# A change to a kernel

A Trainium2 kernel in raw Bass. Each change is traced through the code before it is run; then its result is given, and at the end why.

## The inputs

From the reference program:

~~~python
kernel_name = 'mk_vit_tower_postln_d1_tok_img768_r4_7d75a7'
~~~

The reference program's inputs, by name, type and shape:

~~~text
x: float32 [64, 3, 224, 224]
L0_tok_cls_token: float32 [1, 1, 192]
L0_tok_W: float32 [192, 6912]
L0_tok_b: float32 [192]
L0_attn_W_attn: float32 [192, 576]
L0_attn_b_attn: float32 [576]
L0_attn_W_proj: float32 [192, 192]
L0_attn_b_proj: float32 [192]
L0_ffn_ln1_g: float32 [192]
L0_ffn_ln1_b: float32 [192]
L0_ffn_qkv_w: float32 [576, 192]
L0_ffn_proj_w: float32 [192, 192]
L0_ffn_proj_b: float32 [192]
L0_ffn_ln2_g: float32 [192]
L0_ffn_ln2_b: float32 [192]
L0_ffn_gate_w: float32 [8, 192]
L0_ffn_gate_b: float32 [8]
L0_ffn_w1: float32 [8, 768, 192]
L0_ffn_b1: float32 [8, 768]
L0_ffn_w2: float32 [8, 192, 768]
L0_ffn_b2: float32 [8, 192]
~~~

## The kernel

This version passes the check below. Parts that the changes do not touch are left out, as marked.

~~~python
from contextlib import ExitStack
import numpy as np
import concourse.bass as bass
from concourse import mybir
F32 = mybir.dt.float32
I32 = mybir.dt.int32
ALU = mybir.AluOpType
ACT = mybir.ActivationFunctionType
AX_X = mybir.AxisListType.X
P = 128
BATCH, CHANNELS, SIDE = 64, 3, 224
IMGS = BATCH * CHANNELS
# ... lines 13 to 26 left out
EPS = 1e-5
# ... lines 28 to 38 left out
EXPERTS, HIDDEN, TOPK = 8, 768, 2
HT = HIDDEN // P
REST = DIM - P
W1_COLS = HIDDEN + HIDDEN // 2 + HT
TT = -(-TOKENS // P)
TPAD = TT * P
TC = 3 * P
NC = TT // 3
MT = TOKENS * TOPK // P + EXPERTS - 1
SHARE_T = TT - 1
TAIL = TOKENS - SHARE_T * P
def constants():
# ... lines 51 to 94 left out
    return {"dft": dft, "rank_row": np.ascontiguousarray(rank_row), "swaps": swaps, "rank": rank, "causal": causal, "spread": spread, "own_v": own_v, "identity": np.eye(P, dtype=np.float32),
# ... lines 96 to 99 left out
            "before": (n[:, None] < n[None, :]).astype(np.float32), "all_ones": np.ones((P, P), np.float32),
            "spare_row": (TOPK * TPAD + np.arange(MT * P, dtype=np.int32)).reshape(P, MT),
            "row_number": (np.arange(TOPK)[None, :, None] * TPAD + np.arange(TT)[None, None, :] * P
# ... lines 103 to 136 left out
def spectrum(nc, ctx, sem, xh, table, dft_in, power, w_tok, wt, wt_in, load_constants):
    sb = lambda name, shape, dt=F32: ctx.enter_context(nc.sbuf_tensor(name, shape, dt))
# ... lines 139 to 260 left out
    def program_scalar(act):
# ... lines 262 to 275 left out
        def root(g, j):
# ... lines 277 to 279 left out
            act.activation(out.rearrange("p u k s i -> p (u s) i k"), ss[:, j % SS_RING], ACT.Sqrt
# ... lines 281 to 328 left out
def tokens_of_rings(nc, ctx, sem, rank_row, swaps, index_in, a, table, raw, wt, wt_in, x_all, spare, W, xT, spectrum_done):
    ps = W["psum"]
    sb = lambda name, shape, dt=F32: ctx.enter_context(nc.sbuf_tensor(name, shape, dt))
# ... lines 332 to 335 left out
    in_normed = W["normed"].rearrange("p t e -> p (t e)")
# ... lines 337 to 368 left out
    def program_sync(sp):
        spectrum_done(sp)
        for dst, src in ((ring_pos[:, :, :], a["ring_pos"]), (b_tok[:, :], a["b_tok"].to_broadcast([P, DIM])),
                         (cls[:, :], a["cls"].to_broadcast([BATCH, DIM])),
                         (cls_pos[:, :], a["cls_pos"].to_broadcast([BATCH, DIM]))):
# ... lines 374 to 378 left out
        ones = a["all_ones"].rearrange("(h p) n -> h (p n)", h=2)[:, 0:xT.shape[2]]
# ... lines 380 to 387 left out
    def program_pool(pool):
        pool.wait_ge(index_in, 32)
        spectrum_done(pool)
        def patch_ends():
            for t in range(PATCHES):
                for e in range(2):
                    pool.indirect_dma_start(
                        out=ends(t)[:, e, :], out_offset=None, in_=table[0:RECORDS, :],
                        in_offset=bass.IndirectOffsetOnAxis(
                            ap=rank_row[:, 2 * STEPS + 2 * t + e, None], axis=0)).then_inc(ends_in[t], 16)
        def step(n, j):
# ... lines 399 to 404 left out
            for half in range(2):
                pool.indirect_dma_start(
                    out=rows[:, j % RING, half, :], out_offset=None,
                    in_=table[0:RECORDS if j < PLAIN else ROWS, :],
                    in_offset=bass.IndirectOffsetOnAxis(ap=rank_row[:, 2 * j + half, None], axis=0)
# ... lines 410 to 412 left out
    def by_position(buf, first, count):
        return buf[0:KH, :, 0:TOKENS].rearrange("p h (b s) -> p h s b", s=SEQ)[:, :, bass.ds(first, count), :]
    def lanes_at(first, count):
        return xT[0:KH].rearrange("p h (b s) -> p h s b", s=LANE)[:, :, bass.ds(first, count), :]
    def program_tensor(pe):
        pe.wait_ge(wt_in, 16 * CHANNELS)
        def turn(b, j):
            if isinstance(b, int) and b == 0:
                pe.wait_ge(W["in"], W["in_n"])
                pe.wait_ge(cls_set, 2)
                source, rows_of = cls, BATCH
            else:
                pe.wait_ge(tok_out, b)
                pe.wait_ge(batch_set, b)
                source, rows_of = tok[:, b - 1, :], P
            for h in range(2):
                last = pe.transpose(ps[0:KH, 2, h * P:h * P + rows_of], source[:, h * KH:(h + 1) * KH],
                                    W["identity"][0:rows_of, 0:rows_of])
            last.then_inc(turned, 1)
        def project(b, j):
            pe.wait_ge(batch_set, b + 1)
            at_least(pe, q_out, b)
            at_least(pe, k_out, 2 * b)
            n = BATCH if isinstance(b, int) and b == 0 else P
            for t in range(4):
                for h in range(2):
                    last = pe.matmul(ps[0:KH, 3 + t // 2, t % 2 * P:t % 2 * P + n], W["wqk"][0:KH + h, h, t * KH:(t + 1) * KH],
                                     batchT[0:KH + h, j % 2, h, 0:n], start=(h == 0), stop=(h == 1))
            last.then_inc(batch_mm, 1)
        def step(n, j, pair):
            q, chunk = j // CHUNKS, j % CHUNKS
            if q == 0 and chunk == CLS_TURN_AT:
                turn(0, 0)
            if q >= 1 and chunk == TURN_AT:
                turn(pair, q)
            if chunk == PROJECT_AT:
                project(pair, q)
            if chunk == 0:
                at_least(pe, tok_out, pair - 1)
            pe.wait_ge(points_done, n + 1)
            for c in range(CHANNELS):
                for s in range(2):
                    last = pe.matmul(ps[:, q % 2, 0:DIM],
                                     points[:, j % SWAPPED, c, s].rearrange("p h b -> p (h b)"), wt[:, c, s, chunk, :],
                                     start=(chunk == 0 and c == 0 and s == 0),
                                     stop=(chunk == CHUNKS - 1 and c == CHANNELS - 1 and s == 1))
            last.then_inc(points_used, 1)
# ... lines 460 to 466 stand in the diff
                act.wait_ge(W["in"], W["in_n"])
            cls_batch = isinstance(b, int) and b == 0
            first, count = (0, 1) if cls_batch else (2 * b - 1, 2)
            n = count * BATCH
            act.wait_ge(turned, b + 1)
            part = ps[0:KH, 2, 0:2 * P].rearrange("p (h n) -> p h n", h=2)[:, :, 0:n]
            act.activation(lanes_at(first, count), part.rearrange("p h (s b) -> p h s b", b=BATCH), ACT.Copy)
            at_least(act, batch_mm, b)
            act.activation(batchT[0:KH, j % 2, :, 0:n], part, ACT.Copy).then_inc(batch_set, 1)
        def batch_q(b, j):
            cls_batch = isinstance(b, int) and b == 0
            first, count = (0, 1) if cls_batch else (2 * b - 1, 2)
            n = count * BATCH
            act.wait_ge(batch_mm, b + 1)
            part = ps[0:KH, 3, 0:2 * P].rearrange("p (h n) -> p h n", h=2)[:, :, 0:n]
            act.activation(by_position(q_all, first, count), part.rearrange("p h (s b) -> p h s b", b=BATCH), ACT.Copy
                           ).then_inc(q_out, 1)
        def scale_ends(t):
            act.wait_ge(ends_in[t], 32)
            at_least(act, patch_done, 2 * (t - 1))
            for e in range(2):
                act.activation(ends_scaled[:, t % 2, e, :].rearrange("p (c b) -> p c b", c=CHANNELS),
                               ends(t)[:, e, :].rearrange("p (c s b) -> p c s b", c=CHANNELS, s=2)[:, :, 1, :],
                               ACT.Identity, scale=swaps[:, 0, 2 * STEPS + 2 * t + e, None]).then_inc(ends_scaled_done, 1)
        def step(n, j, pair):
            if isinstance(n, int) and j == PATCH_AT:
                for t in range(PATCHES):
                    scale_ends(t)
            act.wait_ge(gathered[j % RING], n // RING * 32 + 32)
            at_least(act, points_done, n - SCALED + 1)
            for half in range(2):
                last = act.activation(scaled[:, j % SCALED, half, :].rearrange("p (c s b) -> p c s b", c=CHANNELS, s=2),
                                      rows[:, j % RING, half, :].rearrange("p (c s b) -> p c s b", c=CHANNELS, s=2
                                                                           )[:, :, ::-1, :], ACT.Identity,
                                      scale=swaps[:, 0, bass.ds(2 * n + half, 1)])
            last.then_inc(scaled_done, 1)
            q, chunk = j // CHUNKS, j % CHUNKS
            if chunk == COPY_AT:
                batch_copies(pair, q)
            if chunk == Q_AT:
                batch_q(pair, q)
        act.wait_ge(index_in, 32)
        by_pairs(act, step)
        batch_copies(PAIRS, PAIRS)
        batch_q(PAIRS, PAIRS)
    def program_vector(dve):
# ... lines 513 to 517 left out
        dve.tensor_tensor(ring_pos[:, :, :], ring_pos[:, :, :], b_tok[:, None, :].to_broadcast([P, BINS // 2, DIM]),
                          ALU.add).then_inc(adds_set, 1)
        dve.wait_ge(adds_set, 1)
        def finish(q, j):
            dve.wait_ge(points_used, (q + 1) * CHUNKS)
            dve.tensor_tensor(tok[:, bass.ds(q, 1), :], ps[:, j % 2, None, 0:DIM], ring_pos[:, bass.ds(q, 1), :], ALU.add
                              ).then_inc(tok_out, 1)
        def batch_k(b, h):
            cls_batch = isinstance(b, int) and b == 0
            first, count = (0, 1) if cls_batch else (2 * b - 1, 2)
            n = count * BATCH
            dve.wait_ge(batch_mm, b + 1)
            part = ps[0:KH, 4, h * P:h * P + n].rearrange("p (s b) -> p s b", b=BATCH)
            dve.tensor_tensor(by_position(k_own[:, h], first, count),
                              part[:, None, :, :].to_broadcast([KH, HPH, count, BATCH]),
                              W["own"][:, :, None, None].to_broadcast([KH, HPH, count, BATCH]), ALU.mult).then_inc(k_out, 1)
        def join_ends(t):
            at_least(dve, patch_stored[t % 2], t // 2 * 16)
            for e in range(2):
                dve.wait_ge(ends_scaled_done, 2 * t + e + 1)
                dve.scalar_tensor_tensor(
                    out=patch[:, t % 2, :, e, :],
                    in0=ends(t)[:, e, :].rearrange("p (c s b) -> p c s b", c=CHANNELS, s=2)[:, :, 0, :],
                    scalar=swaps[:, 1, 2 * STEPS + 2 * t + e, None],
                    in1=ends_scaled[:, t % 2, e, :].rearrange("p (c b) -> p c b", c=CHANNELS),
                    op0=ALU.mult, op1=ALU.add).then_inc(patch_done, 1)
        def step(n, j, pair):
            if isinstance(n, int) and j == PATCH_AT:
                for t in range(PATCHES):
                    join_ends(t)
            dve.wait_ge(scaled_done, n + 1)
            at_least(dve, points_used, n - SWAPPED + 1)
            for half in range(2):
                kept = rows[:, j % RING, half, :].rearrange("p (d b) -> p d b", b=BATCH)
                other = scaled[:, j % SCALED, half, :].rearrange("p (d b) -> p d b", b=BATCH)
                last = dve.scalar_tensor_tensor(out=points[:, j % SWAPPED].rearrange("p c s h b -> p (c s) h b")[:, :, half, :],
                                                in0=kept, scalar=swaps[:, 1, bass.ds(2 * n + half, 1)], in1=other,
                                                op0=ALU.mult, op1=ALU.add)
            last.then_inc(points_done, 1)
            q, chunk = j // CHUNKS, j % CHUNKS
            if q >= 1 and chunk == FINISH_AT:
                finish(pair - 1, q - 1)
            for h in range(2):
                if chunk == K_AT + h:
                    batch_k(pair, h)
        by_pairs(dve, step)
        finish(PAIRS - 1, PAIRS - 1)
        for h in range(2):
            batch_k(PAIRS, h)
    def done(eng):
        eng.wait_ge(cls_stored, 16)
# ... lines 569 to 574 stand in the diff
    def begin(self, item):
        self.base, self.n = item * self.per, 0
    def did(self, ins):
        self.n += 1
        return ins.then_inc(self.sem, 1)
    def wait(self):
        self.eng.wait_ge(self.sem, self.base + self.n)
    def end(self):
        assert self.n == self.per, self.n
def attention_buffers(sb, space):
    sizes = [AUNITS // 2 * UI * DIM, 2 * 2 * DIM, 4 * 2 * HEADS * SEQ, 2 * LANES * P, 2 * 2 * DIM]
    at = [sum(sizes[:n]) for n in range(6)]
    v_half = lambda buf: buf.rearrange("p (u r g e) -> p u r g e", u=AUNITS // 2, g=2, r=LANES)
    return {
        "v_own": [v_half(space[0:HS, at[0]:at[1]]), v_half(sb("v_own", [HS, sizes[0]])[:])],
        "v": space[:, at[1]:at[2]].rearrange("p (r n) -> p r n", r=2),
        "s": space[:, at[2]:at[3]].rearrange("p (r h t) -> p r h t", r=4, t=SEQ),
        "pT": space[0:HS, at[3]:at[4]].rearrange("p (r n) -> p r n", r=2),
        "o": space[:, at[4]:at[5]].rearrange("p (r h d) -> p r h d", r=2, d=HEAD),
        "mx": sb("mx", [P, AUNITS, 2 * HEADS]),
        "rs": sb("rs", [P, AUNITS, 2 * HEADS]),
        "st": sb("st", [P, TT, 6]),
        "mv": sb("mv", [P, TT, 2]),
        "st_next": sb("st_next", [P, TT, 6]),
        "mv_next": sb("mv_next", [P, TT, 2]),
    }
def inverse_root(pool, W, var, sem, done_before):
    pool.tensor_scalar(var, var, EPS, None, ALU.add).then_inc(sem, 1)
    pool.wait_ge(sem, done_before + 1)
    pool.tensor_tensor(var, var, W["minus_half"][:, :, None].to_broadcast([P, var.shape[1], 1]), ALU.pow
                       ).then_inc(sem, 1)
def statistics(dve, c, x, st, mv, sem):
    for t in range(c * 3, c * 3 + 3):
        last = dve.bn_stats(st[:, t, :], x[:, t, :])
    last.then_inc(sem, 1)
    dve.wait_ge(sem, 2 * c + 1)
    for t in range(c * 3, c * 3 + 3):
        last = dve.bn_aggr(mv[:, t, :], st[:, t, :])
    last.then_inc(sem, 1)
def normalise(dve, c, x, mv, out, powed, sem):
    dve.wait_ge(powed, 2 * (c + 1))
    for t in range(c * 3, c * 3 + 3):
        last = dve.tensor_scalar(out[:, t, :], x[:, t, :], mv[:, t, 0:1], mv[:, t, 1:2], ALU.subtract, ALU.mult)
    last.then_inc(sem, 1)
def attention(sem, name, W, B, layer, raw, x_all, ready):
    S = lambda n: sem(f"{name}_{n}")
    psum = W["psum"]
    xT, q, k_own, v_own, v, s, mx, rs = W["xT"], W["q"], W["k_own"], B["v_own"], B["v"], B["s"], B["mx"], B["rs"]
    pT, o, st, mv = B["pT"], B["o"], B["st"], B["mv"]
    L1 = layer == 1
    xin = W["normed"] if L1 else x_all
# ... lines 626 to 629 left out
    raw_in = [S(f"raw_in{c}") for c in range(NC)] if not L1 else None
    x_tr, xT_done, qk_mm, q_act, k_dve = [S(n) if L1 else None for n in ("x_tr", "xT", "qk_mm", "q_act", "k_dve")]
    v_mm, v_out, own_mm, v_done = S("v_mm"), S("v_out"), S("own_mm"), S("v_done")
    t_tr, tT_done, twice = [S(n) if L1 else None for n in ("t_tr", "tT", "twice")]
    stat0, pow0 = [S(n) if not L1 else None for n in ("stat0", "pow0")]
    xin_done = W["xin_done"]
    sc_mm, maxed, less, exped, summed = S("sc"), S("maxed"), S("less"), S("exp"), S("sum")
    p_tr, pT_done, av, o_done, o_tr, oT_done = S("p_tr"), S("pT"), S("av"), S("o"), S("o_tr"), S("oT")
    proj, z_done, stat1, pow1, normed = S("proj"), S("z"), S("stat1"), S("pow1"), S("normed")
    lanes = xT[0:KH].rearrange("p h (b s) -> p h b s", s=LANE)
    def images_of(c):
        first, last = [min(BATCH, n * TC // SEQ) for n in (c, c + 1)]
        return first, BATCH if c == NC - 1 else last
# ... lines 643 to 651 left out
    def qk_complete(eng):
        if L1:
            eng.wait_ge(q_act, NC * 2)
            eng.wait_ge(k_dve, NC * 2)
# ... lines 656 to 672 left out
    def program_sync(sp):
        if not L1:
            ready(sp)
            for c in range(NC):
# ... lines 677 to 679 left out
            sp.dma_start(x_all[0:TAIL, TT - 1, :], raw[SHARE_T * P:TOKENS, :]).then_inc(raw_in[NC - 1], 16)
# ... lines 681 to 684 left out
    def program_pool(pool):
        pool.wait_ge(W["in"], W["in_n"])
        pool.wait_ge(W["fills_set"], 2)
        for c in range(NC if L1 else NC + 1):
            if c < NC:
                pool.wait_ge(stat1, 2 * (c + 1))
                inverse_root(pool, W, mv[:, c * 3:c * 3 + 3, 1:2], pow1, 2 * c)
            if not L1 and c >= 1:
                pool.wait_ge(stat0, 2 * c)
                inverse_root(pool, W, B["mv_next"][:, c * 3 - 3:c * 3, 1:2], pow0, 2 * (c - 1))
# ... lines 695 to 698 left out
    def program_tensor(pe):
        pe.wait_ge(W["in"], W["in_n"])
        def x_transposes(c):
            pe.wait_ge(xin_done, c + 1)
            for h in range(2):
                at_least(pe, xT_done, 2 * c - 1 + h if c else 0)
                for i in range(3):
                    last = pe.transpose(psum[0:KH, X_BANK + h, i * P:(i + 1) * P], xin[:, c * 3 + i, h * KH:(h + 1) * KH],
                                        W["identity"])
# ... lines 708 to 720 left out
        def project_v(u):
            if L1:
                pe.wait_ge(xT_done, 2 * min(NC, -(-(u + 1) * UT // TC)))
# ... lines 724 to 752 left out
        def p_transposes(u):
            pe.wait_ge(exped, u + 1)
            at_least(pe, pT_done, u)
            for n in range(LANES):
                last = pe.transpose(psum[0:HS, TURN_BANK, n * P:(n + 1) * P],
                                    s[:, u % 4, n * HPH:(n + 1) * HPH, :].rearrange("p h t -> p (h t)"), W["identity"])
# ... lines 759 to 771 left out
        def o_transposes(u):
# ... lines 773 to 775 left out
            for n in range(LANES):
                last = pe.transpose(psum[0:KH, BACK_BANK, n * P:(n + 1) * P],
                                    o[:, u % 2, n * HPH:(n + 1) * HPH, :].rearrange("p h d -> p (h d)"), W["identity"])
# ... lines 779 to 789 left out
        def t_transposes(c):
            pe.wait_ge(normed, c + 1)
            at_least(pe, tT_done, 2 * c)
            for h in range(2):
                for i in range(3):
                    last = pe.transpose(psum[0:KH, h, i * P:(i + 1) * P],
                                        W["normed"][:, c * 3 + i, h * KH:(h + 1) * KH], W["identity"])
# ... lines 797 to 816 left out
        if L1:
# ... lines 818 to 820 left out
            for c in range(NC + 1):
                if c < NC:
# ... lines 823 to 825 left out
    def program_scalar(act):
        act.wait_ge(W["in"], W["in_n"])
        def copy_xT(c):
            for h in range(2):
                act.wait_ge(x_tr, 2 * c + h + 1)
                for at, img, count, pos, n in lane_parts(c):
                    last = act.activation(lanes[:, h, img:img + count, pos:pos + n],
                                          psum[0:KH, X_BANK + h, at:at + count * n].rearrange("p (b s) -> p b s", s=n),
                                          ACT.Identity, scale=W["g1"][:, h:h + 1], bias=W["b1"][:, h:h + 1])
# ... lines 835 to 868 left out
        if L1:
            for c in range(NC):
                act.wait_ge(t_tr, c + 1)
                for h in range(2):
                    act.activation(W["tT"][:, h, c * TC:(c + 1) * TC], psum[0:KH, h, 0:TC], ACT.Identity,
                                   scale=W["g2"][:, h:h + 1], bias=W["b2"][:, h:h + 1]).then_inc(tT_done, 1)
    def program_vector(dve):
        dve.wait_ge(W["in"], W["in_n"])
        def place_k(c):
            first, last_img = images_of(c)
            n = (last_img - first) * SEQ
            for h in range(2):
                dve.wait_ge(qk_mm, c * 4 + 3 + h)
                dve.tensor_tensor(k_own[:, h, :, first * SEQ:last_img * SEQ],
                                  psum[0:KH, QK_BANK[2 + h], None, 0:n].to_broadcast([KH, HPH, n]),
                                  W["own"][:, :, None].to_broadcast([KH, HPH, n]), ALU.mult).then_inc(k_dve, 1)
        if L1:
            for c in range(NC):
                place_k(c)
        marks = 1 if L1 else 2
        def mask_and_max(u):
# ... lines 890 to 892 left out
            if not L1:
                dve.tensor_tensor(s[:, u % 4], scores, W["causal"][:, None, :].to_broadcast([P, 2 * HEADS, SEQ]), ALU.add
# ... lines 895 to 899 left out
            dve.tensor_tensor(s[:, u % 4], scores, mx[:, u, :, None].to_broadcast([P, 2 * HEADS, SEQ]), ALU.subtract
                              ).then_inc(less, 1)
        def sums(u):
# ... lines 903 to 905 left out
            dve.reciprocal(rs[:, u, :], rs[:, u, :]).then_inc(summed, 1)
        def share_out(u):
# ... lines 908 to 910 left out
            dve.tensor_tensor(o[:, u % 2], psum[:, VALUE_BANK, 0:2 * DIM].rearrange("p (h d) -> p h d", d=HEAD),
                              rs[:, u, :, None].to_broadcast([P, 2 * HEADS, HEAD]), ALU.mult).then_inc(o_done, 1)
        def place_v(u):
            dve.wait_ge(own_mm, u + 1)
            for r in range(0, LANES, 2):
                last = dve.tensor_tensor(v_own[u // (G // 2)][:, u % (G // 2), r:r + 2],
                                         psum[0:HS, OWN_BANK + r:OWN_BANK + r + 2, 0:2 * DIM].rearrange(
                                             "p r (g e) -> p r g e", g=2),
                                         W["own_v"][:, None, None, :].to_broadcast([HS, 2, 2, DIM]), ALU.mult)
            last.then_inc(v_done, 1)
        by_units([(1, mask_and_max), (2, sums), (1, place_v), (3, share_out)])
        for c in range(NC + 1 if L1 else NC + 2):
            if c < NC:
                if not L1:
                    dve.wait_ge(raw_in[c], 32 if c == NC - 1 else 16)
# ... lines 926 to 930 left out
                statistics(dve, c, z, st, mv, stat1)
            if 1 <= c <= NC:
                normalise(dve, c - 1, z, mv, W["normed"] if L1 else x_all, pow1, normed)
                if not L1:
                    dve.wait_ge(normed, c)
                    statistics(dve, c - 1, x_all, B["st_next"], B["mv_next"], stat0)
            if not L1 and c >= 2:
                normalise(dve, c - 2, x_all, B["mv_next"], W["normed"], pow0, xin_done)
        dve.wait_ge(normed, NC)
    def done(eng):
        eng.wait_ge(normed, NC)
        if L1:
            eng.wait_ge(tT_done, 2 * NC)
            eng.wait_ge(twice, NC)
    return program_sync, program_pool, program_tensor, program_scalar, program_vector, done
def experts(nc, ctx, sem, W, x_all, xs, marks, results, out, attention_done):
    sb = lambda n, shape, dt=F32: ctx.enter_context(nc.sbuf_tensor(f"moe_{n}", shape, dt))
    S = lambda n: sem(f"moe_{n}")
    w1, normed = W["w1_buf"], W["normed"]
    w2 = W["w2_buf"]
    rowin = sb("rowin", [P, 4, 2 * P])
    rowT = sb("rowT", [P, 2, 2, P])
    w1_now = sb("w1_now", [P, 2, W1_COLS])
    hT = W["z"].rearrange("p t e -> p (t e)")[:, 0:2 * HIDDEN].rearrange("p (r n) -> p r n", r=2)
    y = sb("y", [P, 4, DIM])
    back = W["back"]
    logits = sb("logits", [P, TT, EXPERTS])
    top = sb("top", [P, TT, 8])
    topi = sb("topi", [P, TT, 8], mybir.dt.uint32)
    topf = sb("topf", [P, TT, TOPK])
    e21 = sb("e21", [P, TT])
    den = sb("den", [P, TT])
    share = sb("share", [P, TT, TOPK])
    pick = sb("pick", [P, TOPK, TT, EXPERTS])
    cw = sb("cw", [P, TT, EXPERTS])
    cwT = sb("cwT", [EXPERTS, TPAD])
    both = sb("both", [P, TT + 1, EXPERTS])
    count = sb("count", [P, EXPERTS])
    over = sb("over", [P, EXPERTS, TT])
    tiles = sb("tiles", [P, EXPERTS])
    upto = sb("upto", [P, EXPERTS, EXPERTS])
    end = sb("end", [P, EXPERTS])
    start = sb("start", [P, EXPERTS])
    place = sb("place", [P, TT, EXPERTS])
    picked = sb("picked", [P, TOPK, TT, EXPERTS])
    slot_f = sb("slot_f", [P, TOPK, TT])
    slot = sb("slot", [P, TOPK, TT], I32)
    in_tiles, mark_f = [sb(n, [P, TOPK, TT]) for n in ("in_tiles", "mark_f")]
    reached = sb("reached", [P, TOPK, TT, MT])
    mark_at = sb("mark_at", [P, TOPK, TT], I32)
    past = sb("past", [1, MT, EXPERTS])
    tile_f = sb("tile_f", [1, MT])
# ... lines 983 to 988 stand in the diff
    sent, row_in, x_tr, rowT_done, w1_set, h_mm, g_done, y_mm, y_done = (
        S("sent"), [S(f"row_in{i}") for i in range(4)], S("x_tr"), S("rowT"), S("w1_set"), S("h_mm"), S("g_done"),
        S("y_mm"), S("y"))
    mark = sb("mark", [P, TOPK, TT], I32)
    mark_now = sb("mark_now", [P, MT], I32)
    y_sent = [S(f"y_sent{i}") for i in range(4)]
    marked, mark_set, mark_in, placed = S("marked"), S("mark_set"), S("mark_in"), S("placed")
    back_in = [S(f"back_in{c}") for c in range(NC)]
# ... lines 997 to 1002 stand in the diff
    def tile_rows(t):
        return P if t < SHARE_T else TAIL
    def by_tiles(eng, parts):
        lags = max(lag for lag, _ in parts)
        def step(n, j):
            for lag, f in parts:
                if not isinstance(n, int) or lag <= n < MT + lag:
                    f(n - lag, (j - lag) % U)
        first = 2 * U
        pipeline(eng, step, first, [(first, MT, U)], MT + lags)
    def expert_of(i, engine):
        return nc.values_load(tile_expert[0:1, bass.ds(i, 1)], engines=[engine], min_val=0, max_val=EXPERTS - 1,
                              skip_runtime_bounds_check_because="the table is clamped to the last expert")
    def program_sync(sp):
        attention_done(sp)
        for e in range(0, EXPERTS, 2):
# ... lines 1019 to 1025 stand in the diff
            sp.dma_start(rowin[:, j, DIM:2 * P], xs[bass.ds(i * P, P), P:DIM]).then_inc(row_in[j], 16)
        for i in range(8):
            load(i, i % 4)
        sp.wait_ge(marked, 16 * TOPK * TT)
        sp.dma_start(mark_now[:, :], marks.rearrange("(p i) c -> p (i c)", p=P)).then_inc(mark_in, 16)
        for i in range(8, MT):
            load(i, i % 4)
        for j in range(4):
            sp.wait_ge(y_sent[j], 16 * (MT // 4))
        for c in range(NC):
            full = min((c + 1) * 3, SHARE_T)
            for k in range(TOPK):
                at = k * TPAD
                sp.dma_start(back[:, c * 3:full, k, :],
                             results[at + c * TC:at + full * P, :].rearrange("(t p) e -> p t e", p=P)).then_inc(back_in[c], 16)
                if c == NC - 1:
                    sp.dma_start(back[0:TAIL, SHARE_T, k, :], results[at + SHARE_T * P:at + TOKENS, :]).then_inc(back_in[c], 16)
        flat = out.rearrange("b s e -> (b s) e")
        for c in range(NC):
            sp.wait_ge(final, c + 1)
            full = min((c + 1) * 3, SHARE_T)
            sp.dma_start(flat[c * TC:full * P, :].rearrange("(t p) e -> p t e", p=P), normed[:, c * 3:full, :]
                         ).then_inc(out_done, 16)
        sp.dma_start(flat[SHARE_T * P:TOKENS, :], normed[0:TAIL, SHARE_T, :]).then_inc(out_done, 16)
        sp.wait_ge(out_done, 16 * (NC + 1))
    def program_pool(pool):
        pool.wait_ge(W["xs_set"], 16)
        pool.wait_ge(slot_done, 1)
        for t in range(TT):
# ... lines 1055 to 1061 stand in the diff
        for t in range(TT):
            for k in range(TOPK):
                n = tile_rows(t)
                pool.indirect_dma_start(out=marks, out_offset=bass.IndirectOffsetOnAxis(ap=mark_at[0:n, k, t, None], axis=0),
                                        in_=mark[0:n, k, t, None], in_offset=None).then_inc(marked, 16)
        pool.wait_ge(mark_in, 16)
        for i in range(MT):
# ... lines 1069 to 1077 stand in the diff
        pe.wait_ge(counted, 1)
        pe.matmul(psum[:, 1, 0:(TT + 1) * EXPERTS], W["before"], both[:, :, :].rearrange("p t e -> p (t e)"),
                  start=True, stop=False)
        for ahead in range(TT):
            later = TT - ahead
            last = pe.matmul(psum[:, 1, (ahead + 1) * EXPERTS:(TT + 1) * EXPERTS].rearrange("p (t e) -> p t e", t=later),
                             W["all_ones"], both[:, ahead, None, :].to_broadcast([P, later, EXPERTS]),
                             start=False, stop=(ahead == TT - 1))
        last.then_inc(route_mm, 1)
        pe.wait_ge(cw_set, 1)
        for t in range(TT):
            last = pe.transpose(psum[0:EXPERTS, 3 + t // 4, t % 4 * P:(t % 4 + 1) * P], cw[:, t, :], W["identity"])
        last.then_inc(cw_tr, 1)
        for t in range(TT):
            if t == 0:
                pe.wait_ge(cwT_done, 3)
            at_least(pe, biased, t - 1)
            pe.matmul(psum[:, 6 + t % 2, 0:DIM], cwT[:, t * P:(t + 1) * P], W["b2"], start=True, stop=True
                      ).then_inc(b2_mm, 1)
        pe.wait_ge(biased, TT)
# ... lines 1098 to 1103 stand in the diff
            pe.transpose(psum[:, 0, 0:P], rowin[:, j, 0:P], W["identity"])
            last = pe.transpose(psum[:, 0, P:2 * P], rowin[:, j, P:2 * P], W["identity"])
            last.then_inc(x_tr, 1)
        def hidden(i, j):
            pe.wait_ge(rowT_done, 2 * (i + 1))
            pe.wait_ge(w1_set, i + 1)
            at_least(pe, g_done, 2 * (i - 1))
            def block_of(m):
                return psum[:, 1 + j % 2 * 2 + m % 2, m // 2 * P:(m // 2 + 1) * P]
            for m in range(HT):
                pe.matmul(block_of(m), w1_now[:, j % 2, m * P:(m + 1) * P], rowT[:, j % 2, 0, :], start=(m < 2), stop=False)
            for m in range(HT):
                part = slice(m % 2 * REST, (m % 2 + 1) * REST)
                last = pe.matmul(block_of(m), w1_now[part, j % 2, HIDDEN + m // 2 * P:HIDDEN + (m // 2 + 1) * P],
                                 rowT[part, j % 2, 1, :], start=False, stop=(m >= HT - 2))
                if m >= HT - 2:
                    last.then_inc(h_mm, 1)
        def results(i, j):
            e = expert_of(i, mybir.EngineType.PE)
            pe.wait_ge(g_done, 2 * (i + 1))
            at_least(pe, y_done, i - 1)
            for m in range(HT):
                last = pe.matmul(psum[:, 6 + j % 2, 0:DIM], hT[:, j % 2, m * P:(m + 1) * P],
                                 w2[:, bass.ds(e, 1), m, :].rearrange("p a n -> p (a n)"),
                                 start=(m == 0), stop=(m == HT - 1))
            last.then_inc(y_mm, 1)
        by_tiles(pe, [(0, row_transposes), (1, hidden), (2, results)])
    def program_scalar(act):
        act.wait_ge(route, 3)
        act.activation(e21[:, :], e21[:, :], ACT.Exp).then_inc(e_done, 1)
        act.wait_ge(cw_tr, 1)
        for b in range(3):
            n = min(4, TT - 4 * b) * P
            act.activation(cwT[:, b * 4 * P:b * 4 * P + n], psum[0:EXPERTS, 3 + b, 0:n], ACT.Copy).then_inc(cwT_done, 1)
        def copy_rowT(i, j):
            act.wait_ge(x_tr, i + 1)
            at_least(act, h_mm, 2 * (i - 1))
            for k in range(2):
                act.activation(rowT[:, j % 2, k, :], psum[:, 0, k * P:(k + 1) * P], ACT.Identity,
                               scale=W["g2_rows"][:, k:k + 1], bias=W["be2_rows"][:, k:k + 1]).then_inc(rowT_done, 1)
        def gelu(i, j):
            at_least(act, y_mm, i - 1)
            act.wait_ge(h_mm, 2 * (i + 1))
            for m in range(HT):
                last = act.activation(hT[:, j % 2, m * P:(m + 1) * P],
                                      psum[:, 1 + j % 2 * 2 + m % 2, m // 2 * P:(m // 2 + 1) * P], ACT.Gelu,
                                      bias=w1_now[:, j % 2, W1_COLS - HT + m, None])
# ... lines 1151 to 1159 stand in the diff
        dve.wait_ge(W["logits_mm"], NC)
        c.did(dve.tensor_tensor(logits[:, :, :], psum[:, 2, 0:TT * EXPERTS].rearrange("p (t e) -> p t e", t=TT),
                                W["gate_b"][:, None, :].to_broadcast([P, TT, EXPERTS]), ALU.add))
        c.wait()
        for t in range(TT):
            last = dve.max(top[:, t, :], logits[:, t, :])
        c.did(last)
        c.wait()
        c.did(dve.tensor_tensor(e21[:, :], top[:, :, 1], top[:, :, 0], ALU.subtract))
        for t in range(TT):
            last = dve.max_index(topi[:, t, :], top[:, t, :], logits[:, t, :])
        c.did(last)
        c.wait()
        c.did(dve.tensor_copy(topf[:, :, :], topi[:, :, 0:TOPK]))
        c.wait()
        for k in range(TOPK):
            last = dve.tensor_tensor(pick[:, k], W["iota"][:, None, 0:EXPERTS].to_broadcast([P, TT, EXPERTS]),
                                     topf[:, :, k, None].to_broadcast([P, TT, EXPERTS]), ALU.is_equal)
        c.did(last)
        c.wait()
        c.did(dve.tensor_tensor(both[:, 0:TT, :], pick[:, 0], pick[:, 1], ALU.add))
        c.wait()
        dve.memset(both[:, TT, :], 0.0)
        dve.memset(both[TAIL:P, SHARE_T, :], 0.0).then_inc(counted, 1)
        dve.wait_ge(e_done, 1)
        c.did(dve.tensor_scalar(den[:, :], e21[:, :], 1.0, None, ALU.add))
        c.wait()
        c.did(dve.reciprocal(share[:, :, 0], den[:, :]))
        c.wait()
        c.did(dve.tensor_tensor(share[:, :, 1], e21[:, :], share[:, :, 0], ALU.mult))
        dve.wait_ge(route_mm, 1)
        c.did(dve.tensor_copy(count[:, :], psum[:, 1, TT * EXPERTS:(TT + 1) * EXPERTS]))
        c.wait()
        c.did(dve.tensor_tensor(over[:, :, :], count[:, :, None].to_broadcast([P, EXPERTS, TT]),
                                W["multiples"][:, None, :].to_broadcast([P, EXPERTS, TT]), ALU.is_gt))
        c.wait()
        c.did(dve.tensor_reduce(tiles[:, :], over[:, :, :], AX_X, ALU.add))
        c.wait()
        c.did(dve.tensor_tensor(upto[:, :, :], tiles[:, None, :].to_broadcast([P, EXPERTS, EXPERTS]), W["not_past"],
                                ALU.mult))
        c.wait()
        c.did(dve.tensor_reduce(end[:, :], upto[:, :, :], AX_X, ALU.add))
        c.wait()
        dve.tensor_tensor(start[:, :], end[:, :], tiles[:, :], ALU.subtract).then_inc(sh, 1)
        dve.tensor_tensor(past[:, :, :], end[0:1, None, :].to_broadcast([1, MT, EXPERTS]),
                          W["iota"][0:1, 0:MT, None].to_broadcast([1, MT, EXPERTS]), ALU.is_le).then_inc(sh, 1)
        dve.wait_ge(sh, 2)
        dve.tensor_reduce(tile_f[:, :], past[:, :, :], AX_X, ALU.add).then_inc(sh, 1)
        dve.scalar_tensor_tensor(out=place[:, :, :], in0=start[:, None, :].to_broadcast([P, TT, EXPERTS]),
# ... lines 1209 to 1212 left out
        for k in range(TOPK):
            dve.tensor_tensor(picked[:, k], pick[:, k], place[:, :, :], ALU.mult).then_inc(sh, 1)
        dve.wait_ge(sh, 5 + TOPK)
        dve.tensor_reduce(slot_f[:, :, :], picked[:, :, :, :], AX_X, ALU.add).then_inc(sh, 1)
        dve.wait_ge(sh, 6 + TOPK)
        c.did(dve.tensor_copy(slot[:, :, :], slot_f[:, :, :]))
        c.wait()
        dve.sem_inc(slot_done, 1)
        dve.tensor_copy(tile_expert[:, :], tile_f[:, :]).then_inc(slot_done, 1)
        c.end()
        dve.tensor_scalar(in_tiles[:, :, :], slot_f[:, :, :], 1.0 / P, None, ALU.mult).then_inc(placed, 1)
        dve.tensor_scalar(mark_f[:, :, :], slot_f[:, :, :], float(MT), float(MT * P - 1), ALU.mult, ALU.add).then_inc(placed, 1)
        dve.wait_ge(placed, 2)
        dve.tensor_tensor(reached[:, :, :, :], W["iota"][:, None, None, :].to_broadcast([P, TOPK, TT, MT]),
                          in_tiles[:, :, :, None].to_broadcast([P, TOPK, TT, MT]), ALU.is_le).then_inc(placed, 1)
        dve.wait_ge(placed, 3)
        dve.tensor_reduce(in_tiles[:, :, :], reached[:, :, :, :], AX_X, ALU.add).then_inc(placed, 1)
        dve.wait_ge(placed, 4)
        dve.scalar_tensor_tensor(out=mark_f[:, :, :], in0=in_tiles[:, :, :], scalar=-float(MT * P - 1), in1=mark_f[:, :, :],
                                 op0=ALU.mult, op1=ALU.add).then_inc(placed, 1)
        dve.wait_ge(placed, 5)
        dve.tensor_copy(mark_at[:, :, :], mark_f[:, :, :]).then_inc(placed, 1)
        for k in range(TOPK):
            dve.tensor_tensor(picked[:, k], pick[:, k], share[:, :, k, None].to_broadcast([P, TT, EXPERTS]),
                              ALU.mult).then_inc(sh, 1)
        dve.wait_ge(sh, 6 + 2 * TOPK)
        dve.tensor_tensor(cw[:, :, :], picked[:, 0], picked[:, 1], ALU.add).then_inc(cw_set, 1)
        for t in range(TT):
            dve.wait_ge(b2_mm, t + 1)
            dve.tensor_tensor(x_all[:, t, :], psum[:, 6 + t % 2, 0:DIM], x_all[:, t, :], ALU.add).then_inc(biased, 1)
        dve.wait_ge(slot_done, 2)
        dve.wait_ge(W["w1_in"], 16 * EXPERTS)
        def place_w1(i, j):
            e = expert_of(i, mybir.EngineType.DVE)
            at_least(dve, g_done, 2 * (i - 1))
            dve.tensor_copy(w1_now[:, j % 2, None, :], w1[:, bass.ds(e, 1), :]).then_inc(w1_set, 1)
        def copy_y(i, j):
            dve.wait_ge(y_mm, i + 1)
            at_least(dve, y_sent[j], i // 4 * 16)
            dve.tensor_copy(y[:, j, :], psum[:, 6 + j % 2, 0:DIM]).then_inc(y_done, 1)
        by_tiles(dve, [(0, place_w1), (2, copy_y)])
        for c in range(NC + 1):
            if c < NC:
                dve.wait_ge(back_in[c], 16 * TOPK * (2 if c == NC - 1 else 1))
                for t in range(c * 3, c * 3 + 3):
                    for k in range(TOPK):
                        dve.scalar_tensor_tensor(out=x_all[:, t, :], in0=back[:, t, k, :], scalar=share[:, t, k:k + 1],
                                                 in1=x_all[:, t, :], op0=ALU.mult, op1=ALU.add).then_inc(summed, 1)
# ... lines 1261 to 1266 stand in the diff
INPUTS = ["dft", "rank_row", "swaps", "ring_pos", "cls_pos", "causal", "spread", "own_v", "identity", "own", "before", "all_ones", "iota", "row_number", "spare_row",
          "multiples", "not_past", "x", "cls", "w_tok", "b_tok",
          "wqk0", "wv0", "bqk0", "bv0", "wp0", "bp0", "wqk1", "wv1", "wp1", "bp1",
          "g1", "be1", "g2", "be2", "gate", "gate_b", "w1", "w2", "b2", "g2_rows", "be2_rows"]
def build(nc, a, out):
    dram = lambda name, rows, cols: nc.dram_tensor(name, (rows, cols), F32, kind="Internal").ap()
    table = dram("power_table", ROWS, RECORD)
    raw = dram("ring_tokens", TOKENS, DIM)
    xs = dram("expert_inputs", MT * P, DIM)
    marks = nc.dram_tensor("expert_marks", (MT * P, 1), I32, kind="Internal").ap()
    results = dram("expert_results", TOPK * TPAD + MT * P, DIM)
    with ExitStack() as ctx:
        sem = lambda name: ctx.enter_context(nc.semaphore(name))
        rank_row = ctx.enter_context(nc.sbuf_tensor("rank_row", list(a["rank_row"].shape), I32))
        swaps = ctx.enter_context(nc.sbuf_tensor("swaps", list(a["swaps"].shape), F32))
        index_in, wt_in = sem("index_in"), sem("wt_in")
        power = ctx.enter_context(nc.sbuf_tensor("power", [P, R_BUFS, FREQ * 2 * BATCH], F32))
        again = power[:].rearrange("p u n -> p (u n)")
        K_SIZE = HEADS * TOKENS
        W1_SIZE, W2_SIZE = EXPERTS * W1_COLS, EXPERTS * HT * DIM
        WT_SIZE = CHANNELS * 2 * CHUNKS * DIM
        WT_AT = R_BUFS * FREQ * 2 * BATCH - WT_SIZE
        k_own = again[0:KH, 0:K_SIZE].rearrange("p (a h t) -> p a h t", a=2, t=TOKENS)
        wt = again[:, WT_AT:].rearrange("p (c s k e) -> p c s k e", c=CHANNELS, s=2, e=DIM)
        w1_buf = again[:, 0:W1_SIZE].rearrange("p (e n) -> p e n", e=EXPERTS)
        w2_buf = again[:, K_SIZE:K_SIZE + W2_SIZE].rearrange("p (e m n) -> p e m n", e=EXPERTS, m=HT)
        back = again[:, W1_SIZE:W1_SIZE + TT * TOPK * DIM].rearrange("p (t k e) -> p t k e", t=TT, k=TOPK)
        sb = lambda n, shape, dt=F32: ctx.enter_context(nc.sbuf_tensor(n, shape, dt))
        fills_set, pads_set, loaded, xs_set, w1_in, marks_clear = (
            sem("fills_set"), sem("pads_set"), sem("loaded"), sem("xs_set"),
            sem("w1_in"), sem("marks_clear"))
        loads = []
        def constant(name, shape, *, source=None, broadcast=False):
            buf = sb(f"c_{name}", shape)
            src = a[source or name]
            loads.append((buf[:], src.to_broadcast(shape) if broadcast else src))
            return buf[:]
        shared = {}
        for name, shape in (("identity", [P, P]), ("own", [KH, HPH]), ("before", [P, P]), ("all_ones", [P, P]),
                            ("iota", [P, MT]), ("multiples", [P, TT]), ("not_past", [P, EXPERTS, EXPERTS]),
                            ("causal", [P, SEQ]), ("spread", [P, HS]), ("own_v", [HS, DIM])):
            shared[name] = constant(name, shape)
        layers = []
# ... lines 1310 to 1335 left out
        psum = ctx.enter_context(nc.psum_tensor("psum", [P, 8, 512], F32))
# ... lines 1337 to 1341 left out
        shared.update(psum=psum, minus_half=minus_half[:, :], fills_set=fills_set, pads_set=pads_set,
                      tT=tT_all[0:KH], tT_all=tT_all[:], normed=sb("normed", [P, TT, DIM]),
# ... lines 1344 to 1361 left out
        def _(sp):
# ... lines 1363 to 1369 left out
            sp.dma_start(xs.rearrange("(t p) e -> p t e", p=P), zeros[:, None, :].to_broadcast([P, MT, DIM])
# ... lines 1371 to 1375 left out
        def _(pool):
# ... lines 1377 to 1383 left out
        def _(pe):
# ... lines 1385 to 1392 left out
        def _(act):
# ... lines 1394 to 1401 left out
        def _(dve):
# ... lines 1403 to 1449 left out
~~~

## The check

Each version is built for the chip and then run in the instruction-level simulator with its race detector on. The run must end, and the outputs must be finite and agree with the reference within bounds. A version can fail by a data race, a semaphore race, a deadlock, NaN or inf, wrong values, a read of memory that it has not written, or a refusal by the build. The simulator fills memory that was never written with NaN and refuses most reads of bytes that still belong to an earlier tile.

## Change 1, to the kernel above

~~~diff
--- before.py
+++ after.py
@@ -460,7 +460,9 @@
         for n in range(STEPS):
             step(n, n, n // CHUNKS)
         turn(PAIRS, PAIRS)
+        busy_work(pe, W, ps[:, 7, :], 1)
         project(PAIRS, PAIRS)
+        busy_work(pe, W, ps[:, 7, :], 3)
     def program_scalar(act):
         def batch_copies(b, j):
             if isinstance(b, int) and b == 0:
@@ -569,6 +571,10 @@
         eng.wait_ge(tok_stored, 32)
         eng.wait_ge(turned, PAIRS + 1)
     return program_sync, program_pool, program_tensor, program_scalar, program_vector, done, store_tokens
+def busy_work(pe, W, bank, count):
+    wide = bank.rearrange("p (r n) -> p r n", n=P)
+    for _ in range(count):
+        pe.matmul(wide, W["identity"], W["all_ones"][:, None, :].to_broadcast([P, 4, P]), start=True, stop=True)
 class Chain:
     def __init__(self, eng, sem, per):
         self.eng, self.sem, self.per = eng, sem, per
@@ -983,6 +989,7 @@
     tile_expert = sb("tile_expert", [1, MT], I32)
     st = sb("st", [P, TT, 6])
     mv = sb("mv", [P, TT, 2])
+    eps, unused, eps_set, rooted = sb("eps", [P, 1]), sb("unused", [P, 1]), S("eps_set"), S("rooted")
     psum = W["psum"]
     w2_in, route_mm, route, e_done, counted, slot_done = (
         S("w2_in"), S("route_mm"), S("route"), S("e_done"), S("counted"), S("slot"))
@@ -997,6 +1004,7 @@
     cw_set, cw_tr, cwT_done, b2_mm, biased = S("cw_set"), S("cw_tr"), S("cwT"), S("b2_mm"), S("biased")
     rows_set, summed, stat, powed, final, out_done = (
         S("rows_set"), S("summed"), S("stat"), S("pow"), S("final"), S("out"))
+    sent_early, EARLY_T = S("sent_early"), 6
     U = 4
     ROUTE_MARKS = 16
     HALVES = 2
@@ -1019,7 +1027,8 @@
             sp.dma_start(w2[:, e:e + 2], W["w2"][e * HT:(e + 2) * HT].rearrange("(e m) p n -> p e m n", m=HT)
                          ).then_inc(w2_in, 16)
         sp.dma_start(mark[:, :, :], W["row_number"]).then_inc(mark_set, 16)
-        sp.wait_ge(sent, 16 * TOPK * TT)
+        sp.wait_ge(sent_early, 16 * TOPK * EARLY_T)
+        sp.wait_ge(sent, 16 * TOPK * (TT - EARLY_T))
         def load(i, j):
             at_least(sp, x_tr, i - 3)
             sp.dma_start(rowin[:, j, 0:DIM], xs[bass.ds(i * P, P), :]).then_inc(row_in[j], 16)
@@ -1055,7 +1064,7 @@
             for k in range(TOPK):
                 n = tile_rows(t)
                 pool.indirect_dma_start(out=xs, out_offset=bass.IndirectOffsetOnAxis(ap=slot[0:n, k, t, None], axis=0),
-                                        in_=normed[0:n, t, :], in_offset=None).then_inc(sent, 16)
+                                        in_=normed[0:n, t, :], in_offset=None).then_inc(sent_early if t < EARLY_T else sent, 16)
         pool.wait_ge(W["marks_clear"], 16)
         pool.wait_ge(mark_set, 16)
         pool.wait_ge(placed, 6)
@@ -1069,9 +1078,6 @@
             pool.wait_ge(y_done, i + 1)
             pool.indirect_dma_start(out=results, out_offset=bass.IndirectOffsetOnAxis(
                 ap=mark_now[:, i, None], axis=0), in_=y[:, i % 4, :], in_offset=None).then_inc(y_sent[i % 4], 16)
-        for c in range(NC):
-            pool.wait_ge(stat, 2 * (c + 1))
-            inverse_root(pool, W, mv[:, c * 3:c * 3 + 3, 1:2], powed, 2 * c)
     def program_tensor(pe):
         attention_done(pe)
         pe.wait_ge(W["in"], W["in_n"])
@@ -1098,6 +1104,8 @@
         pe.wait_ge(w2_in, 16 * EXPERTS // 2)
         pe.wait_ge(slot_done, 2)
         pe.wait_ge(rows_set, 1)
+        pe.wait_ge(sent_early, 16 * TOPK * EARLY_T)
+        busy_work(pe, W, psum[:, 5, :], 9)
         def row_transposes(i, j):
             pe.wait_ge(row_in[j], i // 4 * 32 + 32)
             at_least(pe, rowT_done, 2 * i)
@@ -1151,9 +1159,16 @@
                 if m % 3 == 2:
                     last.then_inc(g_done, 1)
         by_tiles(act, [(0, copy_rowT), (1, gelu)])
+        act.wait_ge(eps_set, 1)
+        act.activation(unused[:, :], eps[:, :], ACT.Sqrt)
+        for c in range(NC):
+            act.wait_ge(stat, 2 * (c + 1))
+            var = mv[:, c * 3:c * 3 + 3, 1:2]
+            act.activation(var, var, ACT.Sqrt, bias=eps[:, 0:1]).then_inc(rooted, 1)
     def program_vector(dve):
         attention_done(dve)
         dve.wait_ge(W["in"], W["in_n"])
+        dve.memset(eps[:, :], EPS).then_inc(eps_set, 1)
         dve.memset(back[:, SHARE_T], 0.0).then_inc(rows_set, 1)
         c = Chain(dve, route, ROUTE_MARKS)
         c.begin(0)
@@ -1261,6 +1276,9 @@
                         dve.wait_ge(summed, t * TOPK + k + 1)
                 statistics(dve, c, x_all, st, mv, stat)
             if c >= 1:
+                dve.wait_ge(rooted, c)
+                var = mv[:, c * 3 - 3:c * 3, 1:2]
+                dve.reciprocal(var, var).then_inc(powed, 2)
                 normalise(dve, c - 1, x_all, mv, normed, powed, final)
     sh = S("sh")
     return program_sync, program_pool, program_tensor, program_scalar, program_vector
~~~

### Trace

1. The diff, in order.
 - Tokens, `program_tensor`: `busy_work(pe, W, ps[:, 7, :], 1)` before the last `project`, and 3 more after it. PSUM bank 7; reads `identity` and `all_ones`.
 - `busy_work` itself: matmuls with `start=True, stop=True`, output [P, 4, P].
 - Experts: buffers `eps`, `unused` ([P, 1] each); semaphores `eps_set`, `rooted`, `sent_early`; `EARLY_T = 6`.
 - Sync: waits on `sent_early` and `sent` in place of `sent` alone. Pool: the `xs` scatters increment one or the other.
 - Pool: the last loop (`stat` wait, `inverse_root` into `powed`) is removed.
 - Tensor: waits on `sent_early`, then 9 matmuls into bank 5.
 - Scalar: waits on `eps_set`, a throwaway Sqrt, then per chunk Sqrt of `mv` with bias `eps`, incrementing `rooted`.
 - Vector: memset of `eps`; per chunk a wait on `rooted`, then `reciprocal` with `then_inc(powed, 2)`.

2. Shape of `busy_work`. `bank` is [128, 512] fp32, so `(r n)` with n=128 gives [128, 4, 128]. The moving operand is `all_ones[:, None, :]` broadcast to [P, 4, P], 512 columns; the stationary one is 128x128. The output is 512 fp32 = 2 KiB, exactly one bank, the limit the Trainium skill's page on PSUM gives. A zero-step moving operand already stands in `both[:, ahead, None, :].to_broadcast(...)`. The operands are legal.

3. Are `identity` and `all_ones` loaded at the tokens site? `turn(0, 0)` runs `pe.wait_ge(W["in"], W["in_n"])` earlier in the same queue, at `q == 0 and chunk == CLS_TURN_AT`. Both names are made by `constant(...)` into `shared`, through the one list `loads`. The experts stage reads `W["all_ones"]` on the tensor engine behind that same wait.

4. Does anyone hold bank 7 at the tokens site? Printed token code uses banks 0 and 1 (`q % 2`), 2 (`turn`), 3 and 4 (`project`); none uses 7. The spectrum stage may have used it, and its lines are left out. The last `step` of the tensor queue waited for `points_done`, which needs `scaled_done`, which needs `gathered`, and the pool gathers follow `spectrum_done(pool)`, from a table built out of the spectrum's results. So engine reads of spectrum PSUM lie behind that chain.

5. After the site, layer 0 may use bank 7 through `VALUE_BANK` or others whose numbers are left out. Can a layer 0 reader collide with the 3 trailing matmuls? Any such reader waits for an increment on a later tensor instruction. The Trainium skill's TensorE page says matmuls start and complete in program order, so the busy matmuls are finished by then. A later group that opens with `start=True` clears the bits the busy work set.

6. Does busy work upset `project(PAIRS)`? It sits between `turn` and `project` and has no increments; `turned` and `batch_mm` keep their counts. Banks 3 and 4 are untouched.

7. Bank 5 in experts. The `act` loop `for b in range(3)` with `3 + b` puts the `cw` transposes in banks 3 to 5. The scalar engine's reads there each increment `cwT_done`, and the tensor engine does `pe.wait_ge(cwT_done, 3)` at t = 0, ahead of the new matmuls. Afterwards `row_transposes` uses bank 0, `block_of` gives 1 + {0, 2} + {0, 1} = 1..4, and `results` 6 and 7. Bank 5 has no later user.

8. `sent_early` counts. Three transposes banks mean TT is from 9 to 12, and the chunks of three tiles (`NC = TT // 3`) make it a multiple of 3. With TT = 9: t = 0..5, k = 0..1 gives 12 scatters, 192 = 16·2·6. t = 6..8 gives 6, 96 = 16·2·3. Sync waits for both totals, so every scatter has landed before `load(0, 0)`. Both waits ask for the full sum, so no partial mix of DMA increments can meet them. For TT = 12 the sums are 192 and 192, likewise exact.

9. Could the tensor wait on `sent_early` deadlock? The pool scatters need `xs_set` and `slot_done >= 1`. `slot_done` comes from the vector engine after `route_mm`, which the tensor engine issued much earlier, and the tensor engine has already passed `slot_done >= 2`. Nothing in that pool loop waits for later tensor work. No cycle.

10. Removed pool block: waits `stat` 2(c+1) and two increments of `powed` per chunk. The scalar engine now takes the `stat` wait, 2, 4, 6 for NC = 3; `statistics` increments `stat` twice per chunk, the second on its last `bn_aggr`. So Sqrt of chunk c reads finished `mv`. It writes the same three columns and increments `rooted` to c+1.

11. Vector at loop value c ≥ 1: waits `rooted >= c`, which means chunk c-1 is done. `reciprocal` on `mv[:, 3c-3:3c, 1:2]` matches that chunk. `powed` becomes 2c; `normalise(c - 1)` waits for `2 * c`. At c = 1: 2; c = 2: 4; c = 3: 6. The vector read after vector write is ordered by that semaphore, as the VectorE page demands.

12. Is an increment of 2 on a compute instruction accepted? The Trainium skill's overview speaks of compute semaphores rising by 1, and no printed line has a compute `then_inc` above 1. `then_inc` takes a value and DMAs pass 16. Nothing printed shows a refusal, though this remains a residual risk for the build.

13. Deadlock at the tail? Vector c = 0 issues statistics 0; c = 1 issues statistics 1, then waits for `rooted` 1. The scalar engine reaches its loop after `by_tiles`, whose inputs have all been produced before `back_in`. `eps_set` is raised at the start of the vector program. The chain moves.

14. Who writes `eps`? `dve.memset(eps[:, :], EPS).then_inc(eps_set, 1)`, waited by scalar before the first read. `unused` is only written. Operands: bias [P, 1] fp32 in SBUF, `var` [P, 3, 1] in SBUF; both legal. The two buffers add 8 data bytes per partition.

15. Values: sqrt(var + eps), then reciprocal, equals the old power -0.5. The Trainium skill's measured Sqrt error of some tens of ULP is around 1e-5 at worst. Padding rows with zero variance give 1/sqrt(1e-5), finite. The final `normed` write still follows all scatter reads through sync's two waits, the loads and `back_in`.

16. Weighing. No ordering gap, count error or deadlock was found. The riskiest new access is the in-place use of `mv` across vector, scalar and vector, closed by `dve.wait_ge(rooted, c)` and the `stat` wait. The increment of 2 and hidden bank use are the remaining doubts. The forecast is a pass.

Verdict before the run: it passes the check (chance of passing: 88 in 100).

### Result

The version passed the check.

## Why change 1 passed

A near version failed with a semaphore race:

~~~text
SemaphoreRace: DVE (I-7428) waits for semaphore $249 moe_pow >= 2, which can be met by DVE (I-7426) (incremented it to 2) and also by Activation (I-5786) (incremented it to 3): on hardware the wait may pass after either.
~~~

From that version to this one:

~~~diff
--- before.py
+++ after.py
@@ -990,5 +990,5 @@
     st = sb("st", [P, TT, 6])
     mv = sb("mv", [P, TT, 2])
-    eps, unused, eps_set = sb("eps", [P, 1]), sb("unused", [P, 1]), S("eps_set")
+    eps, unused, eps_set, rooted = sb("eps", [P, 1]), sb("unused", [P, 1]), S("eps_set"), S("rooted")
     psum = W["psum"]
     w2_in, route_mm, route, e_done, counted, slot_done = (
@@ -1165,5 +1165,5 @@
             act.wait_ge(stat, 2 * (c + 1))
             var = mv[:, c * 3:c * 3 + 3, 1:2]
-            act.activation(var, var, ACT.Sqrt, bias=eps[:, 0:1]).then_inc(powed, 1)
+            act.activation(var, var, ACT.Sqrt, bias=eps[:, 0:1]).then_inc(rooted, 1)
     def program_vector(dve):
         attention_done(dve)
@@ -1277,7 +1277,7 @@
                 statistics(dve, c, x_all, st, mv, stat)
             if c >= 1:
-                dve.wait_ge(powed, 2 * c - 1)
+                dve.wait_ge(rooted, c)
                 var = mv[:, c * 3 - 3:c * 3, 1:2]
-                dve.reciprocal(var, var).then_inc(powed, 1)
+                dve.reciprocal(var, var).then_inc(powed, 2)
                 normalise(dve, c - 1, x_all, mv, normed, powed, final)
     sh = S("sh")
~~~

The weak place is the end of experts, where one variance passes from Activation to DVE within each chunk. Activation waits only on `stat`, and DVE issues `statistics` of chunk 1 before it handles chunk 0. So Activation may finish the Sqrt of chunk 1 before DVE's reciprocal of chunk 0.

In the near version both engines incremented `powed` by 1. After the first Sqrt the count is 1. The next increment may come from the reciprocal of chunk 0 or from the Sqrt of chunk 1. Either can satisfy `dve.wait_ge(powed, 2 * (c + 1))`, which is 2 for chunk 0, so `normalise` could start before that reciprocal has landed. The message names this wait, `moe_pow >= 2`, with DVE and Activation as the two sources.

Here each of the two semaphores has one incrementing engine. In this loop Activation raises only `rooted`, and `dve.wait_ge(rooted, c)` needs c Sqrts from that one in-order queue. DVE alone raises `powed`, through `dve.reciprocal(var, var).then_inc(powed, 2)`, so 2c means c reciprocals. Activation running ahead can raise `rooted` early, but it touches another chunk's columns of `mv`.

The rule behind the message: a wait must not be satisfiable by an increment that it did not count, unless that increment is ordered after the wait or after the increments that the wait counted. The simulator pass proves nothing about a chip; a chip run is not run.

The trace in hindsight. The forecast was right. Steps 10 and 11 decided it, with counts that recount correctly: `stat` 2, 4, 6, `rooted` c and `powed` 2c. They never asked whether Activation could run a chunk ahead, nor said that each semaphore has one incrementing engine, which is what the near version lacked. Step 6 is loose: it places the busy work between `turn` and `project`, where only the first of its four matmuls stands; the other three follow `project`.

Step 5 guessed at layer 0 readers of bank 7, and step 4 at spectrum PSUM, on left-out lines; step 15 guessed at padding rows. Step 12's doubt is settled for the build and simulator: an increment of 2 on a compute instruction was accepted. The overview page's rule that compute semaphores increment by 1 is stricter; behaviour on a chip is not run.

To carry over. When a stage is split between two engines, check whether one can run a chunk ahead and meet the other's wait on a shared counter; here a separate semaphore per incrementing engine closes it.
